# Stripe-window attention block summed with a grouped top-six mixture of experts

A Trainium2 kernel in Tile, and a series of changes to it. Each change is traced through the code, then its result is given.

The kernel normalises 2,048 rows on VectorE, scores sixteen experts per row, and sorts the rows by a key so that each tile of 128 sorted rows, listed in `of`, uses few experts. The main loop runs 128 expert slots (six per tile and `NX` extras) as a pipeline of matmuls, transposes and accumulations, while the generator `walk` mixes in the attention steps. Normalised rows with their weights pass through the DRAM tile `xw_d`, and the shared expert's sums pass through `pre_d`. The PSUM pools `ps_u`, `ps_t` and `ps_m` use three, three and two banks, and the large SBUF tiles share slots by tag. The scheduler orders engines and DMAs from recorded reads, writes and slot releases; the stores to `out` are traced before the accumulating DMAs of `added`, and a final dynamic loop handles leftover pairs.

## The inputs

The reference program's inputs, by name, type and shape:

~~~text
L0_attn_x: float32 [2, 1024, 256]
L0_attn_qkv_w: float32 [16, 48]
L0_attn_conv_w0: float32 [8, 1, 3, 3]
L0_attn_conv_b0: float32 [8]
L0_attn_conv_w1: float32 [8, 1, 3, 3]
L0_attn_conv_b1: float32 [8]
L0_attn_proj_w: float32 [16, 16]
L0_attn_proj_b: float32 [16]
L0_attn_ln_w: float32 [16]
L0_attn_ln_b: float32 [16]
L0_ffn_gate_weight: float32 [16, 256]
L0_ffn_e_score_correction_bias: float32 [16]
L0_ffn_gate_proj: float32 [16, 176, 256]
L0_ffn_up_proj: float32 [16, 176, 256]
L0_ffn_down_proj: float32 [16, 256, 176]
L0_ffn_shared_gate_w: float32 [352, 256]
L0_ffn_shared_up_w: float32 [352, 256]
L0_ffn_shared_down_w: float32 [256, 352]
~~~

## The kernel

This version passes the check below.

~~~python
from contextlib import ExitStack
import concourse.bass as bass
import concourse.tile as tile
from concourse import mybir
from concourse._compat import with_exitstack
from concourse.masks import make_identity
F32 = mybir.dt.float32
F16 = mybir.dt.float16
BF16 = mybir.dt.bfloat16
I32 = mybir.dt.int32
AF = mybir.ActivationFunctionType
ALU = mybir.AluOpType
AX = mybir.AxisListType
PE = mybir.EngineType.PE
DVE = mybir.EngineType.DVE
ACT = mybir.EngineType.Activation
PSUM = bass.MemoryType.PSUM
DRAM = bass.MemoryType.DRAM
P = 128
B, H, W = 2, 1024, 256
C = 16
HD = 8
WIN = 8
NW = 4
E, I = 16, 176
HI = I // 2
NG, PER = 4, 4
TOPG, TOPK = 2, 6
SCALE = 2.5
EPS = 1e-5
UNITS = E * I
NCH = 25
ROUTED = UNITS // P
NBLK = 4
TB = 512
ROWS = B * H
NTL = ROWS // P
ROW = W + E
NX = 32
EARLY = 4
KEYBITS = 13
@with_exitstack
def csw_block_moe(ctx: ExitStack, tc: tile.TileContext, x, qkv_w, conv_w0, conv_b0, conv_w1, conv_b1,
                  proj_w, proj_b, ln_w, ln_b, gate_w, e_bias, w1, w2, out):
    nc = tc.nc
    const = ctx.enter_context(tc.tile_pool(name="const", bufs=1))
    big = ctx.enter_context(tc.tile_pool(name="big", bufs=1))
    work = ctx.enter_context(tc.tile_pool(name="work", bufs=1))
    small = ctx.enter_context(tc.tile_pool(name="small", bufs=2))
    route = ctx.enter_context(tc.tile_pool(name="route", bufs=1))
    dram = ctx.enter_context(tc.tile_pool(name="dram", bufs=1, space=DRAM))
    ps_u = ctx.enter_context(tc.tile_pool(name="ps_u", bufs=3, space=PSUM))
    ps_t = ctx.enter_context(tc.tile_pool(name="ps_t", bufs=1, space=PSUM))
    ps_m = ctx.enter_context(tc.tile_pool(name="ps_m", bufs=2, space=PSUM))
    def by_hl(t):
        return t.rearrange("(p l) d -> p l d", l=16)
    x_rows = x.rearrange("b r d -> (b r) d")
    xx = big.tile([P, 16, ROW], F32, name="xx", tag="xx")
    for g in range(4):
        (nc.sync if g % 2 == 0 else nc.scalar).dma_start(out=xx[:, 4 * g : 4 * g + 4, 0:W],
                                                         in_=by_hl(x_rows)[:, 4 * g : 4 * g + 4, :])
    ident = const.tile([P, P], F32, name="ident")
    make_identity(nc, ident)
    eps = const.tile([P, 1], F32, name="eps")
    nc.vector.memset(eps, EPS)
    gw = const.tile([P, 2, E], F32, name="gw")
    nc.sync.dma_start(out=gw, in_=gate_w.rearrange("(h p) e -> p h e", p=P))
    def spread(name, v):
        t = const.tile([P, v.shape[0]], F32, name=name)
        nc.gpsimd.dma_start(out=t, in_=v.partition_broadcast(P))
        return t
    ebias = spread("ebias", e_bias)
    def counted(name, pattern, mult, dtypes, base=0):
        n = pattern[-1][1]
        ints = small.tile([P, n], I32, name=name + "_i", tag=f"ints{n}")
        nc.gpsimd.iota(ints, pattern=pattern, base=base, channel_multiplier=mult)
        out_ = []
        for d in dtypes:
            t = const.tile([P, n], d, name=f"{name}_{len(out_)}")
            nc.vector.tensor_copy(t, ints)
            out_.append(t)
        return out_
    (row_h,) = counted("row", [[1, P]], 0, [F16])
    row_f, row_i = counted("srow", [[1, 16]], 0, [F32, F16])
    (part_no,) = counted("part", [[0, 1]], 1, [F32])
    one_f = const.tile([P, 1], F32, name="one_f")
    nc.vector.memset(one_f, 1.0)
    row_no, row_noh = counted("nat", [[1, 16]], 16, [F32, F16])
    ones = const.tile([P, P], BF16, name="ones")
    nc.vector.memset(ones, 1.0)
    again = const.tile([P, 16, 16], F32, name="again")
    nc.vector.memset(again, 1.0)
    nc.vector.memset(again[:, :, 0:1], 0.0)
    top = const.tile([P, E], I32, name="top")
    nc.vector.memset(top, 1 << (KEYBITS - 1))
    w1s = big.tile([P, 2, 2, UNITS], F32, name="w1s")
    w2s = big.tile([HI, 2, E, W], F32, name="w2s")
    room = big.tile([P, 4096], F32, name="room", tag="oT")
    NS = NCH - ROUTED
    w1h = room[:, 0 : 4 * NS * P].rearrange("p (a h n) -> p a h n", a=2, h=2)
    w2h = room[:, 4 * NS * P : 4 * NS * P + NS * W].rearrange("p (m d) -> p m d", m=NS)
    hmr = room[:, 4 * NS * P + NS * W : 4 * NS * P + NS * W + 3 * TB].rearrange("p (m n) -> p m n", m=3)
    lower = room[:, 4096 - E * E :].rearrange("p (e f) -> p e f", e=E)
    nc.gpsimd.memset(lower, 1.0)
    nc.gpsimd.affine_select(out=lower, in_=lower, pattern=[[1, E], [-1, E]], compare_op=ALU.is_gt, fill=0.0,
                            base=0, channel_multiplier=0)
    w2_flat = w2.rearrange("m p d -> (m p) d")
    for m, g in ((0, 1), (1, 2), (2, 3)):
        nc.gpsimd.tensor_copy(w1h[:, 0, 0, P * m : P * m + 1], xx[:, 4 * g + 3, W - 1 : W])
    nc.gpsimd.tensor_copy(w1s[:, 0, 0, 0:1], xx[:, 15, W - 1 : W])
    for m in range(NS):
        nc.sync.dma_start(out=w1h[:, :, :, P * m : P * m + P], in_=w1[ROUTED + m])
        nc.sync.dma_start(out=w2h[:, m], in_=w2[ROUTED + m])
    for m in range(ROUTED):
        nc.sync.dma_start(out=w1s[:, :, :, P * m : P * m + P], in_=w1[m])
    for s in range(2):
        for q in range(4):
            nc.sync.dma_start(out=w2s[:, s, 4 * q : 4 * q + 4, :],
                              in_=w2_flat[0:UNITS].rearrange("(e s p) d -> s p e d", s=2, p=HI)[s, :, 4 * q : 4 * q + 4])
    lw = spread("lw", ln_w)
    lb = spread("lb", ln_b)
    pb = spread("pb", proj_b)
    qpT = const.tile([4 * C, C], F32, name="qpT")
    nc.gpsimd.dma_start(out=qpT[0 : 3 * C, :], in_=qkv_w.rearrange("i k -> k i"))
    nc.gpsimd.dma_start(out=qpT[3 * C : 4 * C, :], in_=proj_w.rearrange("i k -> k i"))
    wvT = const.tile([C, C], F32, name="wvT")
    nc.gpsimd.dma_start(out=wvT, in_=qkv_w.rearrange("i k -> k i")[2 * C : 3 * C, :])
    tp = const.tile([C, 5], F32, name="tp")
    nc.gpsimd.memset(tp, 0.0)
    taps0, taps1 = (w.rearrange("(c k) -> c k", k=9) for w in (conv_w0, conv_w1))
    nc.gpsimd.dma_start(out=tp[0:HD, 0:3], in_=taps0[:, 3:6])
    for col, k in ((1, 4), (3, 1), (4, 7)):
        nc.gpsimd.dma_start(out=tp[HD:C, col : col + 1], in_=taps1[:, k : k + 1])
    cbc = const.tile([C, 1], F32, name="cbc")
    nc.gpsimd.dma_start(out=cbc[0:HD, :], in_=conv_b0.unsqueeze(1))
    nc.gpsimd.dma_start(out=cbc[HD:C, :], in_=conv_b1.unsqueeze(1))
    band = const.tile([P, 3, 8], F32, name="band")
    nc.gpsimd.memset(band, 1.0)
    for d, shift in enumerate((0, 1, -1)):
        nc.gpsimd.affine_select(out=band[:, d, :], in_=band[:, d, :], pattern=[[-C, 8]], compare_op=ALU.is_ge,
                                fill=0.0, base=C * shift, channel_multiplier=1)
        nc.gpsimd.affine_select(out=band[:, d, :], in_=band[:, d, :], pattern=[[C, 8]], compare_op=ALU.is_ge,
                                fill=0.0, base=C - 1 - C * shift, channel_multiplier=-1)
    xw_d = dram.tile([ROWS, ROW], F32, name="xw_d")
    pre_d = dram.tile([ROWS, W], F32, name="pre_d")
    xnT = big.tile([P, 2, 16, P], F32, name="xnT")
    for g in range(4):
        rows = [xx[:, 4 * g + l, 0:W] for l in range(4)]
        st = small.tile([P, 4, 6], F32, name="st")
        mv = small.tile([P, 4, 2], F32, name="mv")
        for l in range(4):
            nc.vector.bn_stats(out=st[:, l, :], in_=rows[l])
        for l in range(4):
            nc.vector.bn_aggr(out=mv[:, l, :], in_=st[:, l, :])
        rs = small.tile([P, 4], F32, name="rs")
        nc.scalar.activation(rs, mv[:, :, 1], AF.Sqrt, bias=eps)
        nc.vector.reciprocal(rs, rs)
        for l in range(4):
            nc.vector.tensor_scalar(rows[l], rows[l], mv[:, l, 0:1], rs[:, l : l + 1], op0=ALU.subtract, op1=ALU.mult)
        for h in range(2):
            pt = ps_m.tile([P, 4, P], F32, tag="m", name="pt")
            for l in range(4):
                nc.tensor.transpose(pt[:, l, :], rows[l][:, P * h : P * h + P], ident)
            to = xnT[:, h, 4 * g : 4 * g + 4, :]
            if h == 0:
                nc.scalar.copy(to, pt)
            else:
                nc.vector.tensor_copy(to, pt)
    pl = ps_m.tile([P, 16, E], F32, tag="m", name="pl")
    for c in range(16):
        for h in range(2):
            nc.tensor.matmul(pl[:, c, :], lhsT=xnT[:, h, c, :], rhs=gw[:, h, :], start=(h == 0), stop=(h == 1))
    def shared_steps():
        ysh = big.tile([P, 16, W], F32, name="ysh", tag="ysum")
        hms = {}
        def up(k, m):
            if m == 0:
                nc.scalar.dma_start(out=ysh[:, 4 * k : 4 * k + 4, :], in_=by_hl(x_rows)[:, 4 * k : 4 * k + 4, :])
            pg = ps_u.tile([P, TB], F32, tag="u", name="pg")
            pu = ps_u.tile([P, TB], F32, tag="u", name="pu") if m % 2 else ps_t.tile([P, TB], F32, tag="y1", name="pu")
            for half, ps in ((0, pg), (1, pu)):
                for h in range(2):
                    nc.tensor.matmul(ps, lhsT=w1h[:, half, h, P * m : P * m + P],
                                     rhs=xnT[:, h, 4 * k : 4 * k + 4, :].rearrange("p l q -> p (l q)"), start=(h == 0),
                                     stop=(h == 1))
            hm = hmr[:, m]
            nc.scalar.activation(hm, pg, AF.Silu)
            nc.vector.tensor_tensor(hm, hm, pu, ALU.mult)
            hms[k, m] = hm
        def down(k, c):
            py = ps_t.tile([P, W], F32, tag=("y0", "h")[c % 2], name="py", padded_shape=[P, TB])
            for m in range(3):
                nc.tensor.matmul(py, lhsT=hms[k, m][:, P * c : P * c + P], rhs=w2h[:, m], start=(m == 0), stop=(m == 2))
            to = ysh[:, 4 * k + c, :]
            nc.vector.tensor_tensor(to, to, py, ALU.add)
            if c == 3:
                nc.sync.dma_start(out=by_hl(pre_d)[:, 4 * k : 4 * k + 4, :], in_=ysh[:, 4 * k : 4 * k + 4, :])
        for k in range(NBLK):
            for m in range(NS):
                up(k, m)
                yield
            for c in range(4):
                down(k, c)
                yield
    share = shared_steps()
    def meanwhile(n=1):
        for _ in range(n):
            next(share, None)
    full = [P, 16, E]
    tmp = work.tile([P, 8, 16, E], F32, tag="qk", name="tmp")
    sc, ch, above, level, nth, wt, t6, t7 = (tmp[:, n] for n in range(8))
    nc.scalar.activation(sc, pl, AF.Sigmoid)
    nc.vector.tensor_tensor(ch, sc, ebias.unsqueeze(1).to_broadcast(full), ALU.add)
    meanwhile(1)
    chg = ch.rearrange("p c (g j) -> p (c g) j", j=PER)
    a0, a1, a2, a3 = (chg[:, :, j] for j in range(PER))
    tt = [t_.rearrange("p c e -> p (c e)")[:, 64 * n : 64 * n + 64] for t_ in (t6, t7) for n in range(4)]
    nc.vector.tensor_tensor(tt[0], a0, a1, ALU.max)
    nc.vector.tensor_tensor(tt[1], a0, a1, ALU.min)
    nc.vector.tensor_tensor(tt[2], a2, a3, ALU.max)
    nc.vector.tensor_tensor(tt[3], a2, a3, ALU.min)
    nc.vector.tensor_tensor(tt[4], tt[0], tt[2], ALU.max)
    nc.vector.tensor_tensor(tt[5], tt[0], tt[2], ALU.min)
    nc.vector.tensor_tensor(tt[1], tt[1], tt[3], ALU.max)
    nc.vector.tensor_tensor(tt[5], tt[5], tt[1], ALU.max)
    gs = tt[6].rearrange("p (c g) -> p c g", g=NG)
    nc.vector.tensor_tensor(gs.rearrange("p c g -> p (c g)"), tt[4], tt[5], ALU.add)
    meanwhile(1)
    gfull = [P, 16, NG, NG]
    gt = work.tile(gfull, F32, tag="v", name="gt")
    eq = work.tile(gfull, F32, tag="xo", name="eq")
    them, me = gs.unsqueeze(2).to_broadcast(gfull), gs.unsqueeze(3).to_broadcast(gfull)
    nc.vector.tensor_tensor(gt, them, me, ALU.is_gt)
    nc.vector.tensor_tensor(eq, them, me, ALU.is_equal)
    nc.vector.tensor_tensor(eq, eq, lower[:, 0:NG, 0:NG].unsqueeze(1).to_broadcast(gfull), ALU.mult)
    nc.vector.tensor_tensor(gt, gt, eq, ALU.add)
    grank = tt[7].rearrange("p (c g) -> p c g", g=NG)
    nc.vector.tensor_reduce(out=grank, in_=gt, axis=AX.X, op=ALU.add)
    nc.vector.tensor_scalar(grank, grank, float(TOPG), None, op0=ALU.is_lt)
    nc.vector.tensor_tensor(chg, chg, grank.rearrange("p c g -> p (c g)").unsqueeze(2).to_broadcast([P, 64, PER]),
                            ALU.mult)
    meanwhile(1)
    top8 = route.tile([P, 16, 8], F32, name="top8")
    for c in range(16):
        nc.vector.max(out=top8[:, c, :], in_=ch[:, c, :])
    sixth = top8[:, :, TOPK - 1 : TOPK].to_broadcast(full)
    need = route.tile([P, 16], F32, name="need")
    nc.vector.tensor_tensor(above, ch, sixth, ALU.is_gt)
    nc.vector.tensor_tensor(level, ch, sixth, ALU.is_equal)
    nc.vector.tensor_reduce(out=need, in_=above, axis=AX.X, op=ALU.add)
    nc.vector.tensor_scalar(need, need, -1.0, float(TOPK), op0=ALU.mult, op1=ALU.add)
    def scan(to, of):
        flat = [t.rearrange("p a b -> p (a b)") for t in (to, again, of)]
        nc.vector.tensor_tensor_scan(flat[0], flat[1], flat[2], 0.0, op0=ALU.mult, op1=ALU.add)
    meanwhile(1)
    scan(nth, level)
    nc.vector.tensor_tensor(nth, nth, need.unsqueeze(2).to_broadcast(full), ALU.is_le)
    nc.vector.tensor_tensor(nth, nth, level, ALU.mult)
    sel = above
    nc.vector.tensor_tensor(sel, sel, nth, ALU.add)
    meanwhile(1)
    ws = route.tile([P, 16], F32, name="ws")
    nc.vector.tensor_tensor(wt, sel, sc, ALU.mult)
    nc.vector.tensor_reduce(out=ws, in_=wt, axis=AX.X, op=ALU.add)
    nc.vector.tensor_scalar(ws, ws, 1e-20, None, op0=ALU.add)
    nc.vector.reciprocal(ws, ws)
    nc.vector.scalar_tensor_tensor(xx[:, :, W:ROW], wt, SCALE, ws.unsqueeze(2).to_broadcast(full), op0=ALU.mult,
                                   op1=ALU.mult)
    for g in range(4):
        nc.sync.dma_start(out=by_hl(xw_d)[:, 4 * g : 4 * g + 4, :], in_=xx[:, 4 * g : 4 * g + 4, :])
    meanwhile(1)
    nsel = route.tile([P, E], F32, name="nsel")
    nselb = route.tile([P, E], BF16, name="nselb")
    nc.vector.tensor_reduce(out=nsel, in_=sel.rearrange("p c e -> p e c"), axis=AX.X, op=ALU.add)
    nc.vector.tensor_copy(nselb, nsel)
    pn_ = ps_m.tile([P, E], F32, tag="m", name="pn_")
    nc.tensor.matmul(pn_, lhsT=ones, rhs=nselb, start=True, stop=True)
    count = route.tile([P, E], F32, name="count")
    nc.vector.tensor_copy(count, pn_)
    square = [P, E, E]
    them, me = count.unsqueeze(1).to_broadcast(square), count.unsqueeze(2).to_broadcast(square)
    nc.vector.tensor_tensor(t6, them, me, ALU.is_lt)
    nc.vector.tensor_tensor(t7, them, me, ALU.is_equal)
    nc.vector.tensor_tensor(t7, t7, lower, ALU.mult)
    nc.vector.tensor_tensor(t6, t6, t7, ALU.add)
    rank = route.tile([P, E], F32, name="rank")
    ranki = route.tile([P, 2, E], I32, name="ranki")
    bit = route.tile([P, E], F32, name="bit")
    nc.vector.tensor_reduce(out=rank, in_=t6, axis=AX.X, op=ALU.add)
    nc.vector.tensor_copy(ranki[:, 0], rank)
    nc.vector.tensor_tensor(ranki[:, 1], top, ranki[:, 0], ALU.logical_shift_right)
    nc.vector.tensor_copy(bit, ranki[:, 1])
    key = route.tile([P, 16], F32, name="key")
    nc.vector.tensor_tensor(t7, sel, bit.unsqueeze(1).to_broadcast(full), ALU.mult)
    nc.vector.tensor_reduce(out=key, in_=t7, axis=AX.X, op=ALU.add)
    nc.vector.scalar_tensor_tensor(key, key, float(ROWS), row_no, op0=ALU.mult, op1=ALU.add)
    kb = work.tile([P, 16, P], F32, tag="prod", name="kb")
    for q in range(4):
        pk = ps_m.tile([P, 4, P], F32, tag="m", name="pk")
        for l in range(4):
            c = 4 * q + l
            nc.tensor.transpose(pk[:, l, :], key[:, c : c + 1].to_broadcast([P, P]), ident)
        nc.scalar.copy(kb[:, 4 * q : 4 * q + 4, :], pk)
    meanwhile(2)
    kbf = kb.rearrange("p c q -> p (c q)")
    pos = route.tile([P, 16], F32, name="pos")
    for c in range(16):
        if c % 5 in (1, 3):
            junk = work.tile([P, ROWS], BF16, tag="xo", name="junk")
            nc.scalar.activation(junk, kbf, AF.Sign, bias=key[:, c : c + 1], scale=-1.0, accum_out=pos[:, c : c + 1])
            nc.vector.tensor_scalar(pos[:, c : c + 1], pos[:, c : c + 1], float(ROWS - 1), 0.5, op0=ALU.add, op1=ALU.mult)
        else:
            junk = work.tile([P, ROWS], BF16, tag="v", name="junk")
            nc.vector.tensor_scalar(junk, kbf, key[:, c : c + 1], None, op0=ALU.is_lt, op1=ALU.add,
                                    accum_out=pos[:, c : c + 1])
        meanwhile(1)
    cut = route.tile([P, 3, 16], I32, name="cut")
    place = route.tile([P, 2, 16], F16, name="place")
    nc.vector.tensor_copy(cut[:, 2], pos)
    nc.vector.tensor_scalar(cut[:, 0], cut[:, 2], 7, None, op0=ALU.logical_shift_right)
    nc.vector.tensor_scalar(cut[:, 1], cut[:, 2], P - 1, None, op0=ALU.bitwise_and)
    nc.vector.tensor_copy(place, cut[:, 0:2])
    ohp = work.tile([P, 16, P], F16, tag="v", name="ohp")
    oht = work.tile([P, 2, 16, NTL], F16, tag="prod", name="oht")
    selh = route.tile([P, 16, E], F16, name="selh")
    nc.vector.tensor_copy(selh, sel)
    wide, flat = [P, 16, P], [P, 16, NTL]
    nc.vector.tensor_tensor(oht[:, 0], row_i.unsqueeze(1).to_broadcast(flat), place[:, 0].unsqueeze(2).to_broadcast(flat),
                            ALU.is_equal)
    nc.vector.tensor_tensor(ohp, row_h.unsqueeze(1).to_broadcast(wide), place[:, 1].unsqueeze(2).to_broadcast(wide),
                            ALU.is_equal)
    nc.vector.tensor_tensor(oht[:, 1], oht[:, 0], row_noh.unsqueeze(2).to_broadcast(flat), ALU.mult)
    pof = ps_m.tile([P, NTL], F32, tag="m", name="pof")
    for c in range(16):
        nc.tensor.matmul(pof, lhsT=ohp[:, c, :], rhs=oht[:, 1, c, :], start=(c == 0), stop=(c == 15))
    phas = ps_m.tile([NTL, E], F32, tag="m", name="phas")
    for c in range(16):
        nc.tensor.matmul(phas, lhsT=oht[:, 0, c, :], rhs=selh[:, c, :], start=(c == 0), stop=(c == 15))
    of = route.tile([P, NTL], I32, name="of")
    nc.vector.tensor_copy(of, pof)
    diag = route.tile([NTL, NTL, E], BF16, name="diag")
    has = route.tile([NTL, E], F32, name="has")
    nc.vector.tensor_scalar(has, phas, 0.0, None, op0=ALU.is_gt)
    nc.vector.tensor_tensor(diag, has.unsqueeze(1).to_broadcast([NTL, NTL, E]),
                            ident[0:NTL, 0:NTL].unsqueeze(2).to_broadcast([NTL, NTL, E]), ALU.mult)
    pf = ps_m.tile([P, NTL, E], F32, tag="m", name="pf")
    nc.tensor.matmul(pf.rearrange("p t e -> p (t e)"), lhsT=ones[0:NTL, :], rhs=diag.rearrange("p t e -> p (t e)"),
                     start=True, stop=True)
    fl, nth2, more = level, nth, wt
    nc.vector.tensor_copy(fl, pf)
    scan(nth2, fl)
    nc.vector.tensor_tensor(nth2, nth2, fl, ALU.mult)
    six = [P, NTL, TOPK, E]
    first = work.tile(six, F32, tag="prod", name="first")
    nc.vector.tensor_tensor(first, nth2.unsqueeze(2).to_broadcast(six),
                            row_f[:, 1 : TOPK + 1].unsqueeze(1).unsqueeze(3).to_broadcast(six), ALU.is_equal)
    firstb = work.tile(six, BF16, tag="xo", name="firstb")
    nc.vector.tensor_copy(firstb, first)
    nc.vector.tensor_tensor(first, first, row_f.unsqueeze(1).unsqueeze(2).to_broadcast(six), ALU.mult)
    e6f = route.tile([P, NTL, TOPK], F32, name="e6f")
    nc.vector.tensor_reduce(out=e6f.rearrange("p t k -> p (t k)"), in_=first.rearrange("p t k e -> p (t k) e"), axis=AX.X,
                            op=ALU.add)
    e6 = route.tile([1, NTL * TOPK], I32, name="e6")
    nc.vector.tensor_copy(e6, e6f[0:1].rearrange("p t k -> p (t k)"))
    pair_i = work.tile([P, NTL, E], I32, tag="sg", name="pair_i", bufs=2)
    nc.gpsimd.iota(pair_i, pattern=[[E, NTL], [1, E]], base=1, channel_multiplier=0)
    pair_no = t7
    nc.vector.tensor_copy(pair_no, pair_i)
    nc.vector.tensor_scalar(more, nth2, float(TOPK), None, op0=ALU.is_gt)
    upto = above
    nc.vector.tensor_tensor_scan(upto.rearrange("p t e -> p (t e)"), one_f.to_broadcast([P, NTL * E]),
                                 more.rearrange("p t e -> p (t e)"), 0.0, op0=ALU.mult, op1=ALU.add)
    xnum = route.tile([P, 4], F32, name="xnum")
    left = route.tile([1, 1], I32, name="left")
    nc.vector.tensor_scalar(xnum[:, 2:3], upto[:, NTL - 1, E - 1 : E], float(-NX), 0.0, op0=ALU.add, op1=ALU.max)
    nc.vector.tensor_copy(left, xnum[0:1, 2:3])
    nc.vector.tensor_tensor(upto, upto, more, ALU.mult)
    nc.vector.tensor_scalar(xnum[:, 3:4], part_no, 1.0, None, op0=ALU.add)
    px = ps_m.tile([1, 2, P], F32, tag="m", name="px")
    for q in range(2):
        if q:
            nc.vector.tensor_scalar(xnum[:, 3:4], part_no, 1.0 + P, None, op0=ALU.add)
        nc.vector.tensor_scalar(more, upto, xnum[:, 3:4], None, op0=ALU.is_equal)
        nc.vector.tensor_tensor(more, more, pair_no, ALU.mult)
        nc.vector.tensor_reduce(out=xnum[:, q : q + 1], in_=more.rearrange("p t e -> p (t e)"), axis=AX.X, op=ALU.add)
        nc.tensor.matmul(px[:, q, :], lhsT=xnum[:, q : q + 1], rhs=ident, start=True, stop=True)
    NXM = NTL * (E - TOPK)
    xrow = route.tile([1, 3, NXM], I32, name="xrow")
    pxf = px.rearrange("p q n -> p (q n)")[:, 0:NXM]
    nc.vector.tensor_copy(xrow[:, 0], pxf)
    nc.vector.tensor_scalar(xrow[:, 2], pxf, -1.0, 0.0, op0=ALU.add, op1=ALU.max)
    nc.vector.tensor_scalar(xrow[:, 1], xrow[:, 2], 4, None, op0=ALU.logical_shift_right)
    nc.vector.tensor_scalar(xrow[:, 2], xrow[:, 2], E - 1, None, op0=ALU.bitwise_and)
    xflat = xrow.rearrange("p a n -> p (a n)")
    meanwhile(40)
    def weights_prepared():
        qp8 = work.tile([4 * C, 8, C], F32, tag="sg", name="qp8", bufs=2)
        nc.vector.tensor_copy(qp8, qpT.unsqueeze(1).to_broadcast([4 * C, 8, C]))
        pqp = ps_m.tile([P, 4 * C], F32, tag="m", name="pqp")
        nc.tensor.transpose(pqp, qp8.rearrange("k t c -> k (t c)"), ident[0 : 4 * C, 0 : 4 * C])
        qprep = const.tile([P, 4 * C], F32, name="qprep")
        nc.vector.tensor_copy(qprep, pqp)
        qrep, prep = qprep[:, 0 : 3 * C], qprep[:, 3 * C : 4 * C]
        wq = const.tile([P, 3, 8, C], F32, name="wq")
        for s in range(3):
            nc.vector.tensor_tensor(wq[:, s], qrep[:, C * s : C * s + C].unsqueeze(1).to_broadcast([P, 8, C]),
                                    band[:, 0, :].unsqueeze(2).to_broadcast([P, 8, C]), ALU.mult)
        def centred(v):
            m = small.tile([P, 1], F32, tag="cm", name="cm")
            nc.vector.tensor_reduce(out=m, in_=v, axis=AX.X, op=ALU.add)
            nc.vector.tensor_scalar(m, m, 1.0 / C, None, op0=ALU.mult)
            nc.vector.tensor_scalar(v, v, m, None, op0=ALU.subtract)
        centred(prep)
        centred(pb)
        wp = const.tile([P, 8, C], F32, name="wp")
        nc.vector.tensor_tensor(wp, prep.unsqueeze(1).to_broadcast([P, 8, C]),
                                band[:, 0, :].unsqueeze(2).to_broadcast([P, 8, C]), ALU.mult)
        rd = const.tile([C, 5, C], F32, name="rd")
        nc.vector.tensor_tensor(rd, prep[0:C, :].unsqueeze(1).to_broadcast([C, 5, C]),
                                tp.unsqueeze(2).to_broadcast([C, 5, C]), ALU.mult)
        wvr = work.tile([C, 2, 8, C], F32, tag="xd", name="wvr", bufs=2)
        nc.vector.tensor_copy(wvr[:, 0], wvT.unsqueeze(1).to_broadcast([C, 8, C]))
        nc.vector.tensor_copy(wvr[:, 1].rearrange("p t c -> p (t c)"), cbc.to_broadcast([C, P]))
        pm = ps_m.tile([P, 6, C], F32, tag="m", name="pm")
        nc.tensor.matmul(pm[:, 0:5, :].rearrange("p d c -> p (d c)"), lhsT=wvr[:, 0].rearrange("p t c -> p (t c)"),
                         rhs=rd.rearrange("p d c -> p (d c)"), start=True, stop=True)
        nc.tensor.matmul(pm[:, 5, :], lhsT=wvr[:, 1].rearrange("p t c -> p (t c)"), rhs=prep[0:C, :], start=True,
                         stop=True)
        nc.vector.tensor_tensor(pb, pb, pm[:, 5, :], ALU.add)
        mm = const.tile([P, 5, C], F32, name="mm")
        nc.vector.tensor_copy(mm, pm[:, 0:5, :])
        lp = const.tile([P, 3, 8, C], F32, name="lp")
        part = work.tile([P, 2, 8, C], F32, tag="xo", name="part")
        def banded(to, tap, d):
            nc.vector.tensor_tensor(to, mm[:, tap, :].unsqueeze(1).to_broadcast([P, 8, C]),
                                    band[:, d, :].unsqueeze(2).to_broadcast([P, 8, C]), ALU.mult)
        banded(lp[:, 0], 1, 0)
        banded(part[:, 0], 0, 1)
        banded(part[:, 1], 2, 2)
        banded(lp[:, 1], 3, 0)
        banded(lp[:, 2], 4, 0)
        nc.vector.tensor_tensor(lp[:, 0], lp[:, 0], part[:, 0], ALU.add)
        nc.vector.tensor_tensor(lp[:, 0], lp[:, 0], part[:, 1], ALU.add)
        return wq, wp, lp
    wq, wp, lp = weights_prepared()
    oT = big.tile([P, 4, 2, 4, P], F32, name="oT", tag="oT")
    def attention(b, h):
        steps = []
        qk = work.tile([P, 2, 2, 8, WIN, HD], F32, tag="qk", name=f"qk{b}{h}")
        v = work.tile([P, 2, 8, HD, WIN], F32, tag="v", name=f"v{b}{h}")
        s = work.tile([P, 16, WIN, WIN], F32, tag="f1024", name=f"s{b}{h}", bufs=3)
        o = work.tile([P, 16, WIN, HD], F32, tag="f1024", name=f"o{b}{h}", bufs=3)
        xo = work.tile([P, 8, 8, C], F32, tag="xo", name=f"xo{b}{h}")
        sums = small.tile([P, 16, WIN], F32, name=f"sums{b}{h}", tag="sums")
        rows = work.tile([P, 8, P], F32, tag="f1024", name=f"rows{b}{h}", bufs=3)
        full = [P, NW, WIN, WIN, HD]
        def gather():
            for i in range(2):
                nc.scalar.copy(rows[:, 4 * i : 4 * i + 4].rearrange("p i (w r) -> p i w r", r=4),
                               xnT[:, h, :, 64 * b : 64 * b + 64].rearrange("p (i r) (w u) -> p u i w r", r=4, u=2)[:, i])
        def project(i):
            pq = ps_m.tile([P, 3, 8, C], F32, tag="m", name="pq")
            nc.tensor.matmul(pq.rearrange("p s t c -> p (s t c)"), lhsT=rows[:, i],
                             rhs=wq.rearrange("p s t c -> p (s t c)"), start=True, stop=True)
            nc.scalar.copy(qk[:, :, 0, i], pq[:, 0:2, :, 0:HD])
            nc.scalar.copy(qk[:, :, 1, :, i], pq[:, 0:2, :, HD:C])
            nc.scalar.copy(v[:, 0, i], pq[:, 2, :, 0:HD].rearrange("p t c -> p c t"))
            nc.scalar.copy(v[:, 1, :, :, i], pq[:, 2, :, HD:C])
        def scores(n):
            pr = work.tile([P, NW, WIN, WIN, HD], F32, tag="prod", name="pr")
            br, m = n // 8, n % 8
            q_, k_ = (qk[:, part, br, m : m + NW] for part in range(2))
            nc.vector.tensor_tensor(pr, q_.unsqueeze(3).to_broadcast(full), k_.unsqueeze(2).to_broadcast(full), ALU.mult)
            nc.vector.tensor_reduce(out=s[:, n : n + NW], in_=pr, axis=AX.X, op=ALU.add)
        def softmax():
            top = small.tile([P, P], F32, tag="top", name="top")
            rows_s = s.rearrange("p n q k -> p (n q) k")
            nc.vector.tensor_reduce(out=top, in_=rows_s, axis=AX.X, op=ALU.max)
            nc.vector.tensor_tensor(rows_s, rows_s, top.unsqueeze(2).to_broadcast([P, P, WIN]), ALU.subtract)
            nc.scalar.activation(rows_s, rows_s, AF.Exp, scale=HD**-0.5)
            nc.vector.tensor_reduce(out=sums.rearrange("p n q -> p (n q)"), in_=rows_s, axis=AX.X, op=ALU.add)
            nc.vector.reciprocal(sums, sums)
        def values(n):
            pr = work.tile([P, NW, WIN, HD, WIN], F32, tag="prod", name="pv")
            br, m = n // 8, n % 8
            nc.vector.tensor_tensor(pr, s[:, n : n + NW].unsqueeze(3).to_broadcast(full),
                                    v[:, br, m : m + NW].unsqueeze(2).to_broadcast(full), ALU.mult)
            nc.vector.tensor_reduce(out=o[:, n : n + NW], in_=pr, axis=AX.X, op=ALU.add)
        def divide():
            for br in range(2):
                to = xo[:, :, :, HD * br : HD * br + HD]
                if br:
                    to = to.rearrange("p i t c -> p t i c")
                nc.vector.tensor_tensor(to, o[:, 8 * br : 8 * br + 8],
                                        sums[:, 8 * br : 8 * br + 8, :].unsqueeze(3).to_broadcast([P, 8, WIN, HD]),
                                        ALU.mult)
        def transposed(i):
            po = ps_m.tile([P, 4, P], F32, tag="m", name="po")
            for j in range(4):
                nc.tensor.transpose(po[:, j, :], xo[:, i + j].rearrange("p t c -> p (t c)"), ident)
            to = oT.rearrange("p g h r (b w i) -> p g h b i w r", b=B, i=2)[:, :, h, b, i // 4]
            nc.scalar.copy(to, po.rearrange("p j (w r) -> p j w r", r=4))
        steps.append(gather)
        for i in range(8):
            steps.append(lambda i=i: project(i))
        for n in range(0, 16, NW):
            steps.append(lambda n=n: scores(n))
        steps.append(softmax)
        for n in range(0, 16, NW):
            steps.append(lambda n=n: values(n))
        steps.append(divide)
        for i in (0, 4):
            steps.append(lambda i=i: transposed(i))
        return steps
    def edges():
        xe = [work.tile([P, 4, 2, P], F32, tag=tag, name="xe") for tag in ("v", "xo")]
        for t in xe:
            nc.gpsimd.memset(t, 0.0)
        pairs = xnT.rearrange("p h l (q e) -> p l h q e", e=2)
        for h in range(2):
            above, below = (t[:, :, h].rearrange("p l (q e) -> p l q e", e=2) for t in xe)
            nc.vector.tensor_copy(above[:, :, :, 1], pairs[:, 12:16, h, :, 0])
            nc.vector.tensor_copy(below[:, :, :, 0], pairs[:, 0:4, h, :, 1])
        return xe
    def attended(g, xe, att):
        a = work.tile([P, 64, C], F32, tag="f1024", name="a", bufs=3)
        sq = work.tile([P, 64, C], F32, tag="f1024", name="sq", bufs=3)
        xr = work.tile([P, 4, W], F32, tag="f1024", name="xr", bufs=3)
        nc.sync.dma_start(out=xr, in_=by_hl(xw_d)[:, 4 * g : 4 * g + 4, 0:W])
        wide = [P, 64, C]
        for u in range(2):
            pp = ps_m.tile([P, 2, 2, P], F32, tag="m", name="pp")
            for l in range(2):
                hl = 4 * g + 2 * u + l
                for h in range(2):
                    terms = [(xnT[:, h, hl, :], lp[:, 0]),
                             (xnT[:, h, hl - 4, :] if hl >= 4 else xe[0][:, hl, h], lp[:, 1]),
                             (xnT[:, h, hl + 4, :] if hl < 12 else xe[1][:, hl - 12, h], lp[:, 2])]
                    terms.append((oT[:, g, h, 2 * u + l], wp))
                    for n, (l_, r_) in enumerate(terms):
                        nc.tensor.matmul(pp[:, l, h, :], lhsT=l_, rhs=r_.rearrange("p t c -> p (t c)"), start=(n == 0),
                                         stop=(n == len(terms) - 1))
            nc.vector.tensor_tensor(a[:, 32 * u : 32 * u + 32], pp.rearrange("p l h (t c) -> p (l h t) c", c=C),
                                    pb.unsqueeze(1).to_broadcast([P, 32, C]), ALU.add)
        nc.scalar.activation(sq, a, AF.Square)
        var = small.tile([P, 64], F32, tag="var", name="var")
        nc.vector.tensor_reduce(out=var, in_=sq, axis=AX.X, op=ALU.add)
        nc.scalar.activation(var, var, AF.Sqrt, bias=eps, scale=1.0 / C)
        nc.vector.reciprocal(var, var)
        nc.vector.tensor_tensor(a, a, var.unsqueeze(2).to_broadcast(wide), ALU.mult)
        nc.vector.tensor_tensor(a, a, lw.unsqueeze(1).to_broadcast(wide), ALU.mult)
        nc.vector.tensor_tensor(a, a, lb.unsqueeze(1).to_broadcast(wide), ALU.add)
        for m in range(2):
            cols = [t[:, :, 8 * m : 8 * m + 8].rearrange("p n c -> p c n")
                    for t in (a, xr.rearrange("p l (t c) -> p (l t) c", c=C))]
            nc.vector.tensor_tensor(att[m][:, :, 64 * g : 64 * g + 64], cols[0], cols[1], ALU.add)
    xsT = big.tile([P, NTL, 2, P], F32, name="xsT", tag="xx")
    ysum = big.tile([P, NTL, W], F32, name="ysum", tag="ysum")
    nc.gpsimd.memset(ysum[:, EARLY:NTL, :], 0.0)
    wsrt = route.tile([P, 1 + NTL * E], F32, name="wsrt")
    nc.vector.memset(wsrt[:, 0:1], 0.0)
    w6 = route.tile([P, NTL * TOPK], F32, name="w6")
    st_ = {}
    def sorted_tile(t):
        xg = work.tile([P, ROW], F32, tag="xg", name="xg", bufs=3)
        nc.gpsimd.indirect_dma_start(out=xg, out_offset=None, in_=xw_d[:, :],
                                     in_offset=bass.IndirectOffsetOnAxis(ap=of[:, t : t + 1], axis=0))
        px_ = ps_m.tile([P, 2, P], F32, tag="m", name="px_")
        for h in range(2):
            nc.tensor.transpose(px_[:, h, :], xg[:, P * h : P * h + P], ident)
        nc.scalar.copy(xsT[:, t], px_)
        w = wsrt[:, 1 + E * t : 1 + E * t + E]
        nc.vector.tensor_copy(w, xg[:, W:ROW])
        wf = small.tile([P, TOPK, E], F32, tag="wf", name="wf")
        nc.vector.tensor_tensor(wf, firstb[:, t], w.unsqueeze(1).to_broadcast([P, TOPK, E]), ALU.mult)
        nc.vector.tensor_reduce(out=w6[:, TOPK * t : TOPK * t + TOPK], in_=wf, axis=AX.X, op=ALU.add)
    def number(ap, engine, top_):
        return nc.values_load(ap, engines=[engine], min_val=0, max_val=top_,
                              skip_runtime_bounds_check_because="made from a count below it")
    def up(s, lhs, e, w):
        pu = ps_u.tile([P, 2, I], F32, tag="u", name="pr_u")
        for h in range(2):
            nc.tensor.matmul(pu, lhsT=lhs[:, h, :], rhs=w1s[:, :, h, bass.ds(e * I, I)], start=(h == 0), stop=(h == 1))
        sg = work.tile([P, I], F32, tag="sg", name="sg", bufs=2, padded_shape=[P, P + P])
        nc.scalar.activation(sg, pu[:, 0, :], AF.Silu)
        hm = work.tile([P, I], F32, tag="hm", name="hm", bufs=3)
        nc.vector.scalar_tensor_tensor(hm, sg, w, pu[:, 1, :], op0=ALU.mult, op1=ALU.mult)
        return hm
    def hidden(hm):
        ph = ps_t.tile([HI, 2, P], F32, tag="h", name="ph", padded_shape=[HI, 4, P])
        for s in range(2):
            nc.tensor.transpose(ph[:, s, :], hm[:, HI * s : HI * s + HI], ident)
        hT = work.tile([HI, 2, P], F32, tag="hT", name="hT", bufs=2)
        nc.scalar.copy(hT, ph)
        return hT
    def down(py, hT, e, start, stop):
        for s in range(2):
            nc.tensor.matmul(py, lhsT=hT[:, s, :], rhs=w2s[:, s].rearrange("p e d -> p (e d)")[:, bass.ds(e * W, W)],
                             start=start and s == 0, stop=stop and s == 1)
    def sum_tile(n):
        return ps_t.tile([P, W], F32, tag=f"y{n % 2}", name="pr_y", padded_shape=[P, TB])
    def picked(of_, t, name):
        to = work.tile([P, 2, P], F32, tag="xd", name=name, bufs=2)
        nc.scalar.copy(to.rearrange("p h q -> p (h q)"), of_.rearrange("p t h q -> p (t h q)")[:, bass.ds(t * W, W)])
        return to
    sums = {}
    def slots():
        def six_of(t):
            for k in range(TOPK):
                n = TOPK * t + k
                yield ("six", t, k), xsT[:, t], (lambda n=n: number(e6[0:1, n : n + 1], PE, E - 1)), w6[:, n : n + 1]
        for t in range(EARLY):
            yield from six_of(t)
        for n in range(NX):
            lhs = picked(xsT, number(xrow[0:1, 1, n : n + 1], ACT, NTL - 1), "xd")
            pair = number(xrow[0:1, 0, n : n + 1], DVE, NTL * E)
            yield ("extra", n, 0), lhs, (lambda n=n: number(xrow[0:1, 2, n : n + 1], PE, E - 1)), wsrt[:, bass.ds(pair, 1)]
        for t in range(EARLY, NTL):
            yield from six_of(t)
    def finished(what, hT, e):
        kind, n, k = what
        if kind == "six":
            if k == 0:
                sums[n] = sum_tile(n)
            down(sums[n], hT, e, k == 0, k == TOPK - 1)
            if k == TOPK - 1:
                py = sums.pop(n)
                if n < EARLY:
                    nc.scalar.copy(ysum[:, n, :], py)
                else:
                    nc.vector.tensor_tensor(ysum[:, n, :], ysum[:, n, :], py, ALU.add)
                done_tiles.append(n)
        else:
            py = sum_tile(n)
            down(py, hT, e, True, True)
            t = number(xrow[0:1, 1, n : n + 1], DVE, NTL - 1)
            to = ysum.rearrange("p t d -> p (t d)")[:, bass.ds(t * W, W)]
            nc.vector.tensor_tensor(to, to, py, ALU.add)
    done_tiles = []
    def added(t):
        nc.gpsimd.indirect_dma_start(out=out.rearrange("b r d -> (b r) d"),
                                     out_offset=bass.IndirectOffsetOnAxis(ap=of[:, t : t + 1], axis=0),
                                     in_=ysum[:, t, :], in_offset=None, compute_op=ALU.add)
    att = []
    def attention_steps():
        for b in range(B):
            for h in range(2):
                for step in attention(b, h):
                    step()
                    yield
        xe = edges()
        att.extend(work.tile([P, 8, W], F32, tag=tag, name="att") for tag in ("prod", "qk"))
        for g in range(4):
            attended(g, xe, att)
            yield
        for k in range(NBLK):
            part = work.tile([P, 4, W], F32, tag="f1024", name="part", bufs=3)
            to = att[k // 2][:, 4 * (k % 2) : 4 * (k % 2) + 4]
            for b in range(B):
                (nc.sync if b == 0 else nc.scalar).dma_start(
                    out=part[64 * b : 64 * b + 64],
                    in_=pre_d[H * b + 256 * k : H * b + 256 * k + 256, :].rearrange("(c p) d -> p c d", p=64))
            nc.vector.tensor_tensor(to, to, part, ALU.add)
            for b in range(B):
                (nc.sync if b == 0 else nc.scalar).dma_start(
                    out=out[b, 256 * k : 256 * k + 256, :].rearrange("(c p) d -> p c d", p=64),
                    in_=to[64 * b : 64 * b + 64])
            yield
    walk = attention_steps()
    total, done, walking, spread_over = 2 * B * 21 + 4 + NBLK, 0, True, 112
    for t in range(NTL):
        sorted_tile(t)
    pipe, issued = [], 0
    source = slots()
    nslots = NTL * TOPK + NX
    for i in range(nslots + 4):
        entry = next(source, None)
        if entry is not None:
            what, lhs, expert, w = entry
            e = expert()
            pipe.append([what, e, up(i, lhs, e, w)])
        else:
            pipe.append(None)
        if i >= 2 and pipe[i - 2] is not None:
            pipe[i - 2].append(hidden(pipe[i - 2][2]))
        if i >= 3 and pipe[i - 3] is not None:
            finished(pipe[i - 3][0], pipe[i - 3][3], pipe[i - 3][1])
        while walking and done * spread_over <= (i + 1) * total:
            walking = next(walk, "over") != "over"
            done += 1
        if not walking:
            ready = [t for t in done_tiles if t >= EARLY or i >= EARLY * TOPK + NX + 4]
            for t in ready[:1]:
                added(t)
                done_tiles.remove(t)
    for _ in walk:
        pass
    for t in done_tiles:
        added(t)
    count_ = nc.values_load(left, min_val=0, max_val=NTL * (E - TOPK) - NX,
                            skip_runtime_bounds_check_because="a count of at most that")
    with tc.For_i(0, count_, 1) as n:
        at = n + NX
        t = number(xflat[0:1, bass.ds(at + NXM, 1)], ACT, NTL - 1)
        pair = number(xflat[0:1, bass.ds(at, 1)], DVE, NTL * E)
        e = number(xflat[0:1, bass.ds(at + 2 * NXM, 1)], PE, E - 1)
        hm = up(0, picked(xsT, t, "xl"), e, wsrt[:, bass.ds(pair, 1)])
        py = sum_tile(0)
        down(py, hidden(hm), e, True, True)
        ys = work.tile([P, W], F32, tag="sg", name="ys", bufs=2)
        to = small.tile([P, 1], I32, tag="to", name="to")
        nc.scalar.copy(ys, py)
        nc.scalar.copy(to, of[:, bass.ds(t, 1)])
        nc.gpsimd.indirect_dma_start(out=out.rearrange("b r d -> (b r) d"),
                                     out_offset=bass.IndirectOffsetOnAxis(ap=to[:, 0:1], axis=0), in_=ys,
                                     in_offset=None, compute_op=ALU.add)
def kernel(**inputs):
    import numpy as np
    import concourse.bacc as bacc
    from concourse.bass_utils import run_bass_kernel_spmd
    def given(name):
        return np.ascontiguousarray(inputs[name])
    def up_rows(routed, shared):
        w = np.concatenate([given(routed).reshape(-1, W), given(shared)], axis=0)
        w = np.concatenate([w, np.zeros((NCH * P - w.shape[0], W), w.dtype)], axis=0)
        return w.reshape(NCH, P, 2, P).transpose(0, 3, 2, 1)
    w1 = np.stack([up_rows("L0_ffn_gate_proj", "L0_ffn_shared_gate_w"),
                   up_rows("L0_ffn_up_proj", "L0_ffn_shared_up_w")], axis=2)
    w2 = np.concatenate([given("L0_ffn_down_proj").transpose(0, 2, 1).reshape(-1, W),
                         given("L0_ffn_shared_down_w").T], axis=0)
    w2 = np.concatenate([w2, np.zeros((NCH * P - w2.shape[0], W), w2.dtype)], axis=0).reshape(NCH, P, W)
    host = {
        "x": given("L0_attn_x"),
        "qkv_w": given("L0_attn_qkv_w"),
        "conv_w0": given("L0_attn_conv_w0").reshape(-1),
        "conv_b0": given("L0_attn_conv_b0"),
        "conv_w1": given("L0_attn_conv_w1").reshape(-1),
        "conv_b1": given("L0_attn_conv_b1"),
        "proj_w": given("L0_attn_proj_w"),
        "proj_b": given("L0_attn_proj_b"),
        "ln_w": given("L0_attn_ln_w"),
        "ln_b": given("L0_attn_ln_b"),
        "gate_w": given("L0_ffn_gate_weight").T,
        "e_bias": given("L0_ffn_e_score_correction_bias"),
        "w1": w1,
        "w2": w2,
    }
    nc = bacc.Bacc("TRN2", target_bir_lowering=False, num_devices=1)
    arrays, args = {}, []
    for name, a in host.items():
        a = np.ascontiguousarray(a)
        arrays[f"in_{name}_dram"] = a
        args.append(nc.dram_tensor(f"in_{name}_dram", a.shape, mybir.dt.from_np(a.dtype), kind="ExternalInput").ap())
    args.append(nc.dram_tensor("out_dram", (B, H, W), F32, kind="ExternalOutput").ap())
    with tile.TileContext(nc) as tc:
        csw_block_moe(tc, *args)
    r = run_bass_kernel_spmd(nc, [arrays], core_ids=[0])
    return r.results[0]["out_dram"]
~~~

## The check

Each version is built for the chip and then run in the instruction-level simulator with its race detector on. The run must end, and the outputs must be finite and agree with the reference within bounds. A version can fail by a data race (a PSUM bank conflict among them), a semaphore race, a deadlock, NaN or inf, wrong values, a read of memory that it has not written, or a refusal by the build. The simulator fills memory that was never written with NaN and refuses most reads of bytes that still belong to an earlier tile. Tile gives a tile its slot at its first write; tiles of one tag take their slots in the order in which the code first writes them, while other ready work may be reordered; a deadlock over slots is found when the kernel is built.

## Change 1, to the kernel above

~~~diff
--- before.py
+++ after.py
@@ -85,12 +85,18 @@
     (part_no,) = counted("part", [[0, 1]], 1, [F32])
     one_f = const.tile([P, 1], F32, name="one_f")
     nc.vector.memset(one_f, 1.0)
+    (pair_no,) = counted("pairs", [[1, NTL * E]], 0, [F32])
+    pair_no = pair_no.rearrange("p (t e) -> p t e", e=E)
     row_no, row_noh = counted("nat", [[1, 16]], 16, [F32, F16])
     ones = const.tile([P, P], BF16, name="ones")
     nc.vector.memset(ones, 1.0)
     again = const.tile([P, 16, 16], F32, name="again")
     nc.vector.memset(again, 1.0)
     nc.vector.memset(again[:, :, 0:1], 0.0)
+    lower = const.tile([P, E, E], F32, name="lower")
+    nc.gpsimd.memset(lower, 1.0)
+    nc.gpsimd.affine_select(out=lower, in_=lower, pattern=[[1, E], [-1, E]], compare_op=ALU.is_gt, fill=0.0,
+                            base=0, channel_multiplier=0)
     top = const.tile([P, E], I32, name="top")
     nc.vector.memset(top, 1 << (KEYBITS - 1))
     w1s = big.tile([P, 2, 2, UNITS], F32, name="w1s")
~~~

The change adds a `counted` table `pair_no` and a separate `lower` tile to the `const` pool, while the later assignments to both names stay. Two things are to be checked: whether the SBUF pools still fit in a partition with the two new `const` tiles and the `ints256` buffers, and whether every later use of `lower` and `pair_no` reads the values and numbering base it needs.

`counted("pairs", [[1, NTL * E]], 0, [F32])` makes a 256-column I32 tile under a new tag `ints256` of `small`, whose `bufs=2` reserves 2 x 1,024 bytes per partition, and an F32 tile of 1,024 bytes in `const`. The tile `lower` adds 1,024 bytes to `const`. With tiles rounded to 32 bytes, `const` comes to 9,600 bytes, `big` to 144,384, `work` to 48,384 and `small` to 7,040, together 209,408. The Trainium skill, page "SBUF — State Buffer", leaves 208 KiB usable, which is 212,992 bytes, so at most 3,584 remain. `route` is the last SBUF pool opened, and its 24 tiles need 6,784 bytes. It cannot be placed.

The names do no harm. Both reads of `lower` follow `lower = room[:, 4096 - E * E :].rearrange("p (e f) -> p e f", e=E)` and its own fill. The read of `pair_no` follows `pair_no = t7`, filled from `pair_i` with `base=1`. The values would be right, but the allocation of `route` stops the build.

Verdict: the build refuses it.

Result: the version was refused by the build.

~~~text
ValueError: Not enough space for pool "route" with 6.625 kb per partition, max_allocated=0 in MemoryType.SB. There was 3.34375 kb per partition left
  Pool allocated at kernel.py:50
  line 762, in kernel: csw_block_moe(tc, *args)
~~~

## Change 2, to the kernel above

~~~diff
--- before.py
+++ after.py
@@ -427,6 +427,12 @@
         nc.tensor.matmul(pm[:, 5, :], lhsT=wvr[:, 1].rearrange("p t c -> p (t c)"), rhs=prep[0:C, :], start=True,
                          stop=True)
         nc.vector.tensor_tensor(pb, pb, pm[:, 5, :], ALU.add)
+        ppb = ps_m.tile([P, P], F32, tag="m", name="ppb")
+        pb8 = work.tile([P, 8, C], F32, tag="sg", name="pb8", bufs=2)
+        nc.vector.tensor_copy(pb8, pb.unsqueeze(1).to_broadcast([P, 8, C]))
+        nc.tensor.transpose(ppb, pb8.rearrange("p t c -> p (t c)"), ident)
+        pbc = const.tile([P, 1], F32, name="pbc")
+        nc.vector.tensor_copy(pbc, ppb[:, 0:1])
         mm = const.tile([P, 5, C], F32, name="mm")
         nc.vector.tensor_copy(mm, pm[:, 0:5, :])
         lp = const.tile([P, 3, 8, C], F32, name="lp")
@@ -662,12 +668,12 @@
                     in_=pre_d[H * b + 256 * k : H * b + 256 * k + 256, :].rearrange("(c p) d -> p c d", p=64))
             nc.vector.tensor_tensor(to, to, part, ALU.add)
             for b in range(B):
-                (nc.sync if b == 0 else nc.scalar).dma_start(
+                nc.sync.dma_start(
                     out=out[b, 256 * k : 256 * k + 256, :].rearrange("(c p) d -> p c d", p=64),
                     in_=to[64 * b : 64 * b + 64])
             yield
     walk = attention_steps()
-    total, done, walking, spread_over = 2 * B * 21 + 4 + NBLK, 0, True, 112
+    total, done, walking, spread_over = 2 * B * 21 + 8 + NBLK, 0, True, 98
     for t in range(NTL):
         sorted_tile(t)
     pipe, issued = [], 0
~~~

The change derives a per-partition bias `pbc` from `pb` by a transpose, issues all stores from `att` to `out` on `nc.sync`, and alters `total` and `spread_over`. Two things are to be checked: whether `ppb` can get a `ps_m` slot while `pm` is still to be read for `mm`, and whether every store to `out` still precedes the accumulating DMAs of `added`.

`ps_m` has two slots under tag `"m"`. `pm` and `ppb` follow `px`, whose readers fill `xrow`, and `pqp`, read only by `nc.vector.tensor_copy(qprep, pqp)`; none of these readers needs `pm` or `ppb`, and the matmuls into `pm` already need the copy's result through `prep`. The transpose can therefore write `ppb` while `pm` is held. `pm` ends at `nc.vector.tensor_copy(mm, pm[:, 0:5, :])`, which needs nothing from `ppb`, and `ppb` ends at the copy into `pbc`. No circle forms. `pb8` follows `pair_i` and `qp8` in `sg`, both read by then.

`walk` yields 4 x 21 attention steps, 4 of `attended` and 4 blocks, 92 in all. `walking` turns false on the 93rd `next`: 92 x 98 = 9,016 <= (i + 1) x 96 first holds at i = 93, within the 132 trips. `added(t)` stands under `if not walking` or after `for _ in walk`, so all eight stores are traced before it. The recorded write-after-write on `out` makes each accumulate wait for completion semaphores, the ordering that the Trainium skill, page "DMA: Bandwidth & Descriptors", gives.

Verdict: it passes the check.

Result: the version passed the check.

## Change 3, on top of change 2

~~~diff
--- before.py
+++ after.py
@@ -447,8 +447,8 @@
         banded(lp[:, 2], 4, 0)
         nc.vector.tensor_tensor(lp[:, 0], lp[:, 0], part[:, 0], ALU.add)
         nc.vector.tensor_tensor(lp[:, 0], lp[:, 0], part[:, 1], ALU.add)
-        return wq, wp, lp
-    wq, wp, lp = weights_prepared()
+        return wq, wp, lp, pbc
+    wq, wp, lp, pbc = weights_prepared()
     oT = big.tile([P, 4, 2, 4, P], F32, name="oT", tag="oT")
     def attention(b, h):
         steps = []
@@ -519,47 +519,52 @@
             steps.append(lambda i=i: transposed(i))
         return steps
     def edges():
-        xe = [work.tile([P, 4, 2, P], F32, tag=tag, name="xe") for tag in ("v", "xo")]
+        xe = [work.tile([P, 2, 4, P], F32, tag=tag, name="xe") for tag in ("v", "xo")]
         for t in xe:
             nc.gpsimd.memset(t, 0.0)
         pairs = xnT.rearrange("p h l (q e) -> p l h q e", e=2)
         for h in range(2):
-            above, below = (t[:, :, h].rearrange("p l (q e) -> p l q e", e=2) for t in xe)
+            above, below = (t[:, h].rearrange("p l (q e) -> p l q e", e=2) for t in xe)
             nc.vector.tensor_copy(above[:, :, :, 1], pairs[:, 12:16, h, :, 0])
             nc.vector.tensor_copy(below[:, :, :, 0], pairs[:, 0:4, h, :, 1])
         return xe
-    def attended(g, xe, att):
-        a = work.tile([P, 64, C], F32, tag="f1024", name="a", bufs=3)
-        sq = work.tile([P, 64, C], F32, tag="f1024", name="sq", bufs=3)
-        xr = work.tile([P, 4, W], F32, tag="f1024", name="xr", bufs=3)
-        nc.sync.dma_start(out=xr, in_=by_hl(xw_d)[:, 4 * g : 4 * g + 4, 0:W])
-        wide = [P, 64, C]
-        for u in range(2):
-            pp = ps_m.tile([P, 2, 2, P], F32, tag="m", name="pp")
-            for l in range(2):
-                hl = 4 * g + 2 * u + l
-                for h in range(2):
-                    terms = [(xnT[:, h, hl, :], lp[:, 0]),
-                             (xnT[:, h, hl - 4, :] if hl >= 4 else xe[0][:, hl, h], lp[:, 1]),
-                             (xnT[:, h, hl + 4, :] if hl < 12 else xe[1][:, hl - 12, h], lp[:, 2])]
-                    terms.append((oT[:, g, h, 2 * u + l], wp))
-                    for n, (l_, r_) in enumerate(terms):
-                        nc.tensor.matmul(pp[:, l, h, :], lhsT=l_, rhs=r_.rearrange("p t c -> p (t c)"), start=(n == 0),
-                                         stop=(n == len(terms) - 1))
-            nc.vector.tensor_tensor(a[:, 32 * u : 32 * u + 32], pp.rearrange("p l h (t c) -> p (l h t) c", c=C),
-                                    pb.unsqueeze(1).to_broadcast([P, 32, C]), ALU.add)
-        nc.scalar.activation(sq, a, AF.Square)
-        var = small.tile([P, 64], F32, tag="var", name="var")
+    def attended(g, h, xe, att):
+        if h == 0:
+            xr = work.tile([P, 4, W], F32, tag="f1024", name="xr", bufs=3)
+            nc.sync.dma_start(out=xr, in_=by_hl(xw_d)[:, 4 * g : 4 * g + 4, 0:W])
+            room_ = [work.tile([P, 2, TB], F32, tag="f1024", name=name, bufs=3) for name in ("a", "sq")]
+            xrs[g] = [xr] + room_
+        xr, a_, sq_ = xrs[g]
+        pp = ps_m.tile([P, 4, P], F32, tag="m", name="pp")
+        terms = [(lp[:, 0], xnT[:, h, 4 * g : 4 * g + 4, :]),
+                 (lp[:, 1], xnT[:, h, 4 * g - 4 : 4 * g, :] if g > 0 else xe[0][:, h]),
+                 (lp[:, 2], xnT[:, h, 4 * g + 4 : 4 * g + 8, :] if g < 3 else xe[1][:, h]),
+                 (wp, oT[:, g, h])]
+        for n, (l_, r_) in enumerate(terms):
+            nc.tensor.matmul(pp.rearrange("p l q -> p (l q)"), lhsT=l_.rearrange("p t c -> p (t c)"),
+                             rhs=r_.rearrange("p l q -> p (l q)"), start=(n == 0), stop=(n == len(terms) - 1))
+        aT = a_[:, h].rearrange("p (l q) -> p l q", l=4)
+        nc.scalar.activation(aT, pp, AF.Identity, bias=pbc)
+        pa = ps_m.tile([P, 4, P], F32, tag="m", name="pa")
+        for l in range(4):
+            nc.tensor.transpose(pa[:, l, :], aT[:, l, :], ident)
+        rows_a = pa.rearrange("p l (t c) -> p (l t) c", c=C)
+        wide = [P, 32, C]
+        sq, a = (t[:, h].rearrange("p (n c) -> p n c", c=C) for t in (sq_, a_))
+        nc.scalar.activation(sq, rows_a, AF.Square)
+        var = small.tile([P, 32], F32, tag="var", name="var")
         nc.vector.tensor_reduce(out=var, in_=sq, axis=AX.X, op=ALU.add)
         nc.scalar.activation(var, var, AF.Sqrt, bias=eps, scale=1.0 / C)
         nc.vector.reciprocal(var, var)
-        nc.vector.tensor_tensor(a, a, var.unsqueeze(2).to_broadcast(wide), ALU.mult)
+        nc.vector.tensor_tensor(a, rows_a, var.unsqueeze(2).to_broadcast(wide), ALU.mult)
         nc.vector.tensor_tensor(a, a, lw.unsqueeze(1).to_broadcast(wide), ALU.mult)
         nc.vector.tensor_tensor(a, a, lb.unsqueeze(1).to_broadcast(wide), ALU.add)
         for m in range(2):
-            cols = [t[:, :, 8 * m : 8 * m + 8].rearrange("p n c -> p c n")
-                    for t in (a, xr.rearrange("p l (t c) -> p (l t) c", c=C))]
-            nc.vector.tensor_tensor(att[m][:, :, 64 * g : 64 * g + 64], cols[0], cols[1], ALU.add)
+            to = att[m].rearrange("p n (l d) -> p n l d", d=16)[:, :, 4 * g : 4 * g + 4, 8 * h : 8 * h + 8]
+            one = a.rearrange("p (l t) c -> p c l t", t=8)[:, 8 * m : 8 * m + 8]
+            two = xr.rearrange("p l (t c) -> p c l t", c=C)[:, 8 * m : 8 * m + 8, :, 8 * h : 8 * h + 8]
+            nc.vector.tensor_tensor(to, one, two, ALU.add)
+    xrs = {}
     xsT = big.tile([P, NTL, 2, P], F32, name="xsT", tag="xx")
     ysum = big.tile([P, NTL, W], F32, name="ysum", tag="ysum")
     nc.gpsimd.memset(ysum[:, EARLY:NTL, :], 0.0)
@@ -657,13 +662,14 @@
         xe = edges()
         att.extend(work.tile([P, 8, W], F32, tag=tag, name="att") for tag in ("prod", "qk"))
         for g in range(4):
-            attended(g, xe, att)
-            yield
+            for h in range(2):
+                attended(g, h, xe, att)
+                yield
         for k in range(NBLK):
             part = work.tile([P, 4, W], F32, tag="f1024", name="part", bufs=3)
             to = att[k // 2][:, 4 * (k % 2) : 4 * (k % 2) + 4]
             for b in range(B):
-                (nc.sync if b == 0 else nc.scalar).dma_start(
+                nc.sync.dma_start(
                     out=part[64 * b : 64 * b + 64],
                     in_=pre_d[H * b + 256 * k : H * b + 256 * k + 256, :].rearrange("(c p) d -> p c d", p=64))
             nc.vector.tensor_tensor(to, to, part, ALU.add)
~~~

The change splits `attended` by `h`, computes it transposed with `pbc` as bias, transposes it back, and loads every `part` on `nc.sync`. Two things are to be checked: whether `xr`, `a_` and `sq_`, kept in `xrs` across both halves, get and release the three `f1024` slots without a cycle, and whether the new views of `xe`, `oT`, `xr` and `att` address the same elements as before.

In `attended(g, 0)` the load of `xr`, the Identity into `a_` and the Square into `sq_` are the first writes: three tiles, three `f1024` slots. Their last accesses lie in `attended(g, 1)`: the `var` reduction reads `sq_`, and the add into `att[1]` reads `a_` and `xr`. The next group's `xr` waits for one of these, and group g reads nothing of group g + 1, so no circle closes. A release hangs on recorded accesses, not on the dict `xrs`. `pp` and `pa` fill the two `ps_m` slots; the multiply that overwrites `aT` reads `rows_a`, made by the transposes that read `aT`.

`xe[0][:, h]` holds planes 0 to 3 for g = 0 and `xe[1][:, h]` those for g = 3; the other groups take planes 4g - 4 or 4g + 4 onward. `oT[:, g, h]` is the former four slices. Swapped operands give rows (t c) by 512 columns, one bank, and partition 16t + c gets `pb`'s channel c. The `att` column 16(4g + l) + 8h + t equals the former 64g + n, and `xr` uses block 8h + t.

Verdict: it passes the check.

Result: the version passed the check.

## Change 4, to the kernel above

~~~diff
--- before.py
+++ after.py
@@ -234,7 +234,7 @@
     nc.vector.tensor_tensor(eq, them, me, ALU.is_equal)
     nc.vector.tensor_tensor(eq, eq, lower[:, 0:NG, 0:NG].unsqueeze(1).to_broadcast(gfull), ALU.mult)
     nc.vector.tensor_tensor(gt, gt, eq, ALU.add)
-    grank = tt[7].rearrange("p (c g) -> p c g", g=NG)
+    grank = route.tile([P, 16, NG], F32, name="grank")
     nc.vector.tensor_reduce(out=grank, in_=gt, axis=AX.X, op=ALU.add)
     nc.vector.tensor_scalar(grank, grank, float(TOPG), None, op0=ALU.is_lt)
     nc.vector.tensor_tensor(chg, chg, grank.rearrange("p c g -> p (c g)").unsqueeze(2).to_broadcast([P, 64, PER]),
@@ -321,7 +321,7 @@
     nc.vector.tensor_scalar(cut[:, 1], cut[:, 2], P - 1, None, op0=ALU.bitwise_and)
     nc.vector.tensor_copy(place, cut[:, 0:2])
     ohp = work.tile([P, 16, P], F16, tag="v", name="ohp")
-    oht = work.tile([P, 2, 16, NTL], F16, tag="prod", name="oht")
+    oht = route.tile([P, 2, 16, NTL], F16, name="oht")
     selh = route.tile([P, 16, E], F16, name="selh")
     nc.vector.tensor_copy(selh, sel)
     wide, flat = [P, 16, P], [P, 16, NTL]
~~~

The change moves `grank` from a slice of `tmp` and `oht` from the `prod` tag of `work` into tiles of their own in `route`. Two things are to be checked: whether the SBUF pools still fit in a partition with both tiles added to `route`, and whether `first`, now the next tile of tag `prod` after `kb`, is written only after the last read of `kbf`.

`grank` is [128, 16, 4] in F32, 256 bytes per partition, and `oht` is [128, 2, 16, 16] in F16, 1,024 bytes. The 24 tiles already in `route` take 6,784 bytes with 32-byte rounding, so the pool now needs 8,064. Nothing shrinks in exchange: `tmp` keeps tag `qk` at 8,192 bytes, and `kb` keeps tag `prod` at 8,192. `const` holds 7,552 bytes, `big` 144,384, `work` 48,384 and `small` 4,992, together 205,312. The 208 KiB that the Trainium skill, page "SBUF — State Buffer", calls usable are 212,992 bytes, which leaves at most 7,680 for `route`, the last SBUF pool opened. It is at least 384 bytes too large, so the build cannot place it.

The `prod` tag itself is in order. Sixteen passes read `kbf`, each filling one column of `pos`. `cut` copies all of `pos`, and from it follow `place`, `oht`, `phas`, `has`, `diag`, `pf`, `fl` and `nth2`, which `first` reads. Its first write thus follows the last read of `kb`. The refusal comes from the size of `route` alone.

Verdict: the build refuses it.

Result: the version was refused by the build.

~~~text
ValueError: Not enough space for pool "route" with 7.875 kb per partition, max_allocated=0 in MemoryType.SB. There was 7.34375 kb per partition left
  Pool allocated at kernel.py:50
  line 756, in kernel: csw_block_moe(tc, *args)
~~~

## Change 5, on top of change 3

~~~diff
--- before.py
+++ after.py
@@ -674,12 +674,12 @@
                     in_=pre_d[H * b + 256 * k : H * b + 256 * k + 256, :].rearrange("(c p) d -> p c d", p=64))
             nc.vector.tensor_tensor(to, to, part, ALU.add)
             for b in range(B):
-                nc.sync.dma_start(
+                (nc.sync if b == 0 else nc.scalar).dma_start(
                     out=out[b, 256 * k : 256 * k + 256, :].rearrange("(c p) d -> p c d", p=64),
                     in_=to[64 * b : 64 * b + 64])
             yield
     walk = attention_steps()
-    total, done, walking, spread_over = 2 * B * 21 + 8 + NBLK, 0, True, 98
+    total, done, walking, spread_over = 2 * B * 21 + 4 + NBLK, 0, True, 112
     for t in range(NTL):
         sorted_tile(t)
     pipe, issued = [], 0
~~~

The change issues the second store of each `att` block to `out` on `nc.scalar` and sets `total` and `spread_over` to pace `walk` more slowly. Two things are to be checked: whether all steps of `walk` are issued before any `added` accumulates into `out`, and whether the scalar queue's stores can wait for the add into `to` without blocking activations that this add depends on.

`walk` in the version it starts from yields 4 x 21 attention steps, 4 x 2 of `attended` and 4 blocks, 96 in all. `total` is now 2 x 2 x 21 + 4 + 4 = 92. The 97th `next`, which returns `"over"`, needs 96 x 112 = 10,752 <= (i + 1) x 92, which first holds at i = 116 of the 132 trips. Until then `if not walking` keeps `added` from being traced, so all eight stores come first. Trips 116 to 131 place one `added` each, sixteen in all. The recorded write-after-write on `out` makes each accumulate wait for the stores to complete.

The scalar store for block k waits for the add into `to`. That add reads `att` and `part`. `att` comes from VectorE adds behind the Identity, Square and Sqrt of `attended`, all traced before the first block. Both `part` loads are on `nc.sync`, and their `f1024` slots are freed by the last `attended` or an earlier block's add. Add k + 1 needs no ScalarE work behind store k, so the wait blocks nothing that it depends on.

Verdict: it passes the check.

Result: the version passed the check.
